# A change to a kernel

A Trainium2 kernel in raw Bass. Each change is traced through the code before it is run; then its result is given, and at the end why.

## The inputs

From the reference program:

~~~python
kernel_name = 'mk_macaron_d1_jaxref_r8_473f1d'
~~~

The reference program's inputs, by name, type and shape:

~~~text
L0_attn_x: float32 [8, 512, 128]
L0_attn_Wq: float32 [128, 1024]
L0_attn_Wk: float32 [128, 1024]
L0_attn_Wv: float32 [128, 1024]
L0_attn_Wb: float32 [128, 8]
L0_attn_Wa: float32 [128, 8]
L0_attn_Wo: float32 [1024, 128]
L0_attn_ln1_w: float32 [128]
L0_attn_ln1_b: float32 [128]
L0_attn_ln2_w: float32 [128]
L0_attn_ln2_b: float32 [128]
L0_attn_W1: float32 [128, 512]
L0_attn_b1: float32 [512]
L0_attn_W2: float32 [512, 128]
L0_attn_b2: float32 [128]
L0_ffn_w1_w: float32 [512, 128]
L0_ffn_w1_s: float32 [512]
L0_ffn_w2_w: float32 [512, 128]
L0_ffn_w2_s: float32 [512]
L0_ffn_h1_w: float32 [512, 512]
L0_ffn_h1_s: float32 [512]
L0_ffn_h2_w: float32 [512, 512]
L0_ffn_h2_s: float32 [512]
L0_ffn_w3_w: float32 [128, 512]
L0_ffn_w3_s: float32 [128]
~~~

## The kernel

This version passes the check below. Parts that the changes do not touch are left out, as marked.

~~~python
from contextlib import ExitStack
import concourse.bass as bass
from concourse import mybir
B, T, D, H, HID = 8, 512, 128, 8, 512
C = 128
NC = T // C
U = NC * H
KB = HID // 128
BS = 32
NBLK = C // BS
EPS_LN, EPS_L2 = 1e-5, 1e-6
NEG = -1e30
# ... lines 13 to 15 left out
def build_program(nc, d):
# ... lines 17 to 19 left out
    with ctx:
        def sb(name, shape, dt=f32):
            return ctx.enter_context(nc.sbuf_tensor(name, shape, dt))
        def sem(name):
            return ctx.enter_context(nc.semaphore(name))
# ... lines 25 to 35 left out
        s1, s2, sh1, sh2, b1 = (cols[:, 4 * i:4 * i + 4] for i in range(5))
        ln1w, ln1b, ln2w, ln2b = (cols[:, 20 + i:21 + i] for i in range(4))
# ... lines 38 to 58 stand in the diff
        hid = [t[:, :].rearrange("p (k n) -> p k n", k=KB) for t in big]
        own, other = {"f1": hid[1], "f2": hid[0]}, {"f1": hid[0], "f2": hid[1]}
        qk = [t[:, :].rearrange("p (s h n) -> p s h n", s=2, h=H) for t in big]
        mid = sb("mid", [128, H * 128])
        sg = mid[:, :].rearrange("p (s n) -> p s n", s=2)
        qT = mid[:, :].rearrange("p (h n) -> p h n", h=H)
        oT = qT
        V = sb("V", [128, U, 128])
        KD = sb("KD", [128, U, 128])
        KT = sb("KT", [128, U, 128])
        QET = sb("QET", [128, U, 128])
        R = sb("R", [128, U, 128])
        MT = sb("MT", [128, U, 128])
        TB = sb("TB", [128, U, 64])
# ... lines 73 to 76 left out
        absz = sb("absz", [128, NC * 2 * H])
        ez = sb("ez", [128, NC * 2 * H])
# ... lines 79 to 86 stand in the diff
        kds = sb("kds", [128, U])
        eg = sb("eg", [128, U])
        egn = sb("egn", [128, U])
        egC = sb("egC", [128, U])
# ... lines 91 to 96 left out
        bank = [ctx.enter_context(nc.psum_tensor(f"bank{i}", [128, 512], f32)) for i in range(8)]
        def heads(bk):
# ... lines 99 to 104 stand in the diff
        ld_h = sem("ld_h")
        ld_a = sem("ld_a")
        c_mem = sem("c_mem")
        c_pool = sem("c_pool")
        c_dve = sem("c_dve")
        st_out = sem("st_out")
        class Site:
            def __init__(self, n, steps=1):
                self.steps = steps
                self.stats, self.aggr, self.var = sem(n + "_stats"), sem(n + "_aggr"), sem(n + "_var")
                self.sq, self.newton, self.rows = sem(n + "_sq"), sem(n + "_newton"), sem(n + "_rows")
# ... lines 116 to 118 left out
        ln_f = {"f1": Site("lnf1", RSQRT_STEPS), "f2": Site("lnf2", RSQRT_STEPS)}
        ln_m, ln_n0, ln_n1 = Site("lnm"), Site("lnn0"), Site("lnn1")
        def ffn_sems(n):
            names = ("tr", "xT", "gate", "silu", "hid", "l2", "g2", "l3", "g3", "l4", "sc", "res")
            return {k: sem(f"{n}_{k}") for k in names}
        F = {"f1": ffn_sems("f1"), "f2": ffn_sems("f2")}
        ld_x1 = sem("ld_x1")
# ... lines 126 to 134 stand in the diff
        p_unit, p_kd, p_qe = sem("p_unit"), sem("p_kd"), sem("p_qe")
        p_tr, p_trc = sem("p_tr"), sem("p_trc")
        p_kq, p_am = sem("p_kq"), sem("p_am")
        b_out, b_in = sem("b_out"), sem("b_in")
        b_init, b_prod, b_R = sem("b_init"), sem("b_prod"), sem("b_R")
        b_Tout, b_Rout = sem("b_Tout"), sem("b_Rout")
        b_TB, b_Rin = sem("b_TB"), sem("b_Rin")
        j_full, j_dve, j_act = sem("j_full"), sem("j_dve"), sem("j_act")
        s_ks, s_rhs = sem("s_ks"), sem("s_rhs")
        s_w, s_wc = sem("s_w"), sem("s_wc")
        s_up, s_S = sem("s_up"), sem("s_S")
        s_o, s_oc = sem("s_o"), sem("s_oc")
        s_y, s_xa = sem("s_y"), sem("s_xa")
        m_tr, m_xT, m_up, m_gelu, m_down = (sem("m_" + k) for k in ("tr", "xT", "up", "gelu", "down"))
        m_xab, m_xab2, m_x2 = sem("m_xab"), sem("m_xab2"), sem("m_x2")
        JOINS = [("p32", (0, 0)), ("p32", (1, 0)), ("p32", (0, 1)), ("p32", (1, 1)),
# ... lines 151 to 153 left out
        def join_result(n):
            kind, part = JOINS[n]
            bk = bank[6 + n % 2]
            if kind in ("p64", "r64"):
                u = slice(8 * part, 8 * part + 8)
                src = bk[:, :].rearrange("p (u n) -> p u n", u=8)
# ... lines 160 to 163 left out
            src = bk[:, :].rearrange("p (u n) -> p u n", u=16)
# ... lines 165 to 169 left out
        def _(sp):
            def rows_of(x, b):
                return x[bass.ds(b, 1), :, :].rearrange("o (c p) n -> p (o c) n", p=128)
            def load_xin(b):
                if not isinstance(b, int) or b > 0:
                    sp.wait_ge(F["f1"]["tr"], b)
                sp.dma_start(xin[:, :, :], rows_of(d["x"], b)).then_inc(ld_x, 16)
            def load_x1(b):
                if not isinstance(b, int) or b > 0:
                    sp.wait_ge(x1_moved, b)
                sp.dma_start(x1[:, :, :], rows_of(d["x"], b)).then_inc(ld_x1, 16)
            load_xin(0)
            for dst, src in ((cols[:, :], d["cols"]), (w1[:, :], d["w1T"]), (w2[:, :], d["w2T"])):
                sp.dma_start(dst, src).then_inc(ld_w, 16)
            for dst, src in ((h1[:, :, :], d["h1T"].rearrange("(k p) n -> p k n", p=128)),
# ... lines 185 to 188 left out
                sp.dma_start(dst, src).then_inc(ld_h, 16)
            load_x1(0)
            for dst, src in ((wba[:, 0:H], d["Wb"]), (wba[:, H:], d["Wa"]),
# ... lines 192 to 195 left out
                sp.dma_start(dst, src).then_inc(ld_a, 16)
            def P(b):
                for c in range(NC):
                    sp.wait_ge(p_am, b * 16 + 4 * c + 3)
                    for p in range(NBLK):
                        r = slice(BS * p, BS * p + BS)
                        sp.dma_start(blocks_out[p, H * c:H * c + H, :, :].rearrange("u j i -> j u i"),
                                     R[r, H * c:H * c + H, r]).then_inc(b_out, 16)
                sp.wait_ge(b_out, b * 256 + 256)
                sp.dma_start(blkA[:, :], blocks_out.rearrange("p u j i -> (p u) (j i)")).then_inc(b_in, 16)
            def back(b):
                sp.wait_ge(b_prod, b * 2 * (BS - 1) + 2 * (BS - 1))
                sp.dma_start(t_back.rearrange("p u i c -> (p u) (i c)"), blkT[:, :]).then_inc(b_Tout, 16)
                sp.wait_ge(b_R, b + 1)
                sp.dma_start(r_back.rearrange("p u c i -> (p u) (c i)"), blkA[:, :]).then_inc(b_Rout, 16)
                sp.wait_ge(b_Tout, b * 16 + 16)
                for p, col in ((0, 0), (2, 0), (1, BS)):
                    sp.dma_start(TB[BS * p:BS * p + BS, :, col:col + BS],
                                 t_back[p, :, :, :].rearrange("u i c -> i u c")).then_inc(b_TB, 16)
                sp.wait_ge(b_Rout, b * 16 + 16)
# ... lines 216 to 249 stand in the diff
                                   ).then_inc(p_norm, 1)
            def scaled(b, c):
                u = slice(H * c, H * c + H)
# ... lines 253 to 265 stand in the diff
                pool.wait_ge(b_init, b * 2 + 2)
                pool.wait_ge(b_in, b * 16 + 16)
                steps = 2 * (BS - 1)
                for j in range(BS - 1):
# ... lines 270 to 273 left out
                    pool.tensor_tensor(prod, A3[:, j, j + 1:].unsqueeze(2).to_broadcast([128, n, m]),
                                       T3[:, j:j + 1, 0:m].to_broadcast([128, n, m]), ALU.mult).then_inc(b_prod, 1)
                    pool.wait_ge(b_prod, b * steps + 2 * j + 1)
                    pool.tensor_tensor(T3[:, j + 1:, 0:m], T3[:, j + 1:, 0:m], prod, ALU.subtract).then_inc(b_prod, 1)
                pool.wait_ge(b_prod, b * steps + steps)
                pool.tensor_tensor(A3, T3.rearrange("q i c -> q c i"),
                                   ones[:, :].unsqueeze(2).to_broadcast([128, BS, BS]), ALU.mult).then_inc(b_R, 1)
            def M(b):
                pool.wait_ge(s_xa, b * NC + NC)
                pool.wait_ge(x1_moved, b + 1)
                pool.tensor_tensor(x1m[:, :, :], xa[:, :, :], x1m[:, :, :], ALU.add).then_inc(m_xab, 1)
                pool.wait_ge(m_xab, b + 1)
                pool.tensor_tensor(x1m[:, :, :], x1m[:, :, :],
                                   b2row[:, :].unsqueeze(1).to_broadcast([128, NC, D]), ALU.add).then_inc(m_xab2, 1)
            def inverse(s, b):
                pool.wait_ge(s.var, b + 1)
                pool.tensor_tensor(s.rs[:, :], s.ve[:, :], mhalf[:, :].to_broadcast([128, NC]), ALU.pow
# ... lines 291 to 296 stand in the diff
                norms(b, 1), scaled(b, 1)
                if with_m:
                    inverse(ln_m, b - 1)
                for c in range(2, NC):
                    norms(b, c), scaled(b, c)
                invert(b)
# ... lines 303 to 311 stand in the diff
            def rsqrt(done, b, x, y, ta, tb):
                n = b * RSQRT_STEPS
                dve.tensor_scalar(ta.bitcast(i32), x.bitcast(i32), 1, None, ALU.arith_shift_right).then_inc(done, 1)
                dve.wait_ge(done, n + 1)
                dve.tensor_scalar(y.bitcast(i32), ta.bitcast(i32), -1, 0x5F3759DF, ALU.mult, ALU.add).then_inc(done, 1)
                for i in range(3):
                    dve.wait_ge(done, n + 3 * i + 2)
                    dve.tensor_tensor(ta, y, y, ALU.mult).then_inc(done, 1)
# ... lines 320 to 325 left out
            def moments(s, b, x):
# ... lines 327 to 332 left out
                dve.tensor_tensor(s.tb[:, :], s.st[:, :, 2], s.st[:, :, 5], ALU.add).then_inc(s.aggr, 1)
# ... lines 334 to 336 left out
                dve.scalar_tensor_tensor(out=s.ta[:, :], in0=s.ta[:, :], scalar=0.25, in1=s.ta[:, :],
                                         op0=ALU.mult, op1=ALU.mult).then_inc(s.sq, 1)
                dve.wait_ge(s.sq, b + 1)
                dve.tensor_tensor(s.ve[:, :], s.ve[:, :], s.ta[:, :], ALU.add).then_inc(s.var, 1)
            def normed(s, b, x, out):
# ... lines 342 to 345 left out
                last.then_inc(s.rows, 1)
# ... lines 347 to 364 left out
            def gating(n, b, blocks):
                f = F[n]
                for o in blocks:
                    dve.wait_ge(f["gate"], b * 2 * KB + 2 * o + 2)
                    dve.wait_ge(f["silu"], b * KB + o + 1)
                    dve.scalar_tensor_tensor(out=own[n][:, o, :], in0=bank[1 + 2 * (o % 2)][:, :], scalar=s2[:, o:o + 1],
                                             in1=sg[:, o % 2, :], op0=ALU.mult, op1=ALU.mult).then_inc(f["hid"], 1)
            def result(n, b, x):
                f = F[n]
                dve.wait_ge(f["l4"], b + 1)
                dve.tensor_tensor(xn[:, :, :], heads(bank[4]), s3row[:, :].unsqueeze(1).to_broadcast([128, NC, D]),
                                  ALU.mult).then_inc(f["sc"], 1)
                dve.wait_ge(f["sc"], b + 1)
                dve.tensor_tensor(x[:, :, :], xn[:, :, :], x[:, :, :], ALU.add).then_inc(f["res"], 1)
# ... lines 379 to 381 left out
            def N0(b):
                dve.wait_ge(F["f1"]["res"], b + 1)
                layernorm(ln_n0, b, x1, n0)
            def N1(b):
                dve.wait_ge(ln_n0.rows, b + 1)
                layernorm(ln_n1, b, n0, xn1)
            def gates(b):
                dve.wait_ge(n_logit, b + 1)
                z = bank[2][:, 0:NC * 2 * H]
                dve.tensor_scalar(lz[:, :], z, -1.0, None, ALU.mult).then_inc(n_abs, 1)
# ... lines 392 to 395 left out
                l4 = lz[:, :].rearrange("p (c s h) -> p c s h", c=NC, s=2)
                for s, dst in ((0, lgb), (1, lga)):
# ... lines 398 to 410 stand in the diff
                    dve.wait_ge(b_Tout, b * 16)
                dve.memset(blkT[:, :], 0.0).then_inc(b_init, 1)
                dve.wait_ge(b_init, b * 2 + 1)
                dve.memset(blkT[:, 0:BS * BS:BS + 1], 1.0).then_inc(b_init, 1)
                dve.wait_ge(n_bias, b + 1)
                dve.tensor_tensor(kdl[:, :], biasj[:, :], gn[:, U:2 * U], ALU.add).then_inc(p_kdl, 1)
                dve.wait_ge(p_gexp, b + 1)
                dve.tensor_scalar(egn[:, :], eg[:, :], -1.0, None, ALU.mult).then_inc(p_egn, 1)
            def squares(b, c):
# ... lines 420 to 425 left out
                dve.tensor_tensor(bsq[:, :, :], bst[:, :, 1::3], bst[:, :, 1::3], ALU.mult).then_inc(p_ss1, 1)
                dve.wait_ge(p_ss1, k + 1)
                dve.scalar_tensor_tensor(out=bss[:, :, :], in0=bsq[:, :, :], scalar=64.0, in1=bst[:, :, 2::3],
                                         op0=ALU.mult, op1=ALU.add).then_inc(p_ss2, 1)
                dve.wait_ge(p_ss2, k + 1)
                dve.scalar_tensor_tensor(out=ssq[:, :], in0=bss[:, :, 0], scalar=EPS_L2, in1=bss[:, :, 1],
                                         op0=ALU.add, op1=ALU.add).then_inc(p_ssq, 1)
            def unit(b, c):
                dve.wait_ge(p_norm, b * NC + c + 1)
                flat = qk[c % 2].rearrange("p s h n -> p (s h) n")
# ... lines 436 to 442 stand in the diff
                    dve.tensor_tensor(R[:, u, :], heads(bank[6]), MT[:, u, :], ALU.mult).then_inc(p_am, 1)
                    dve.wait_ge(p_kq, b * 16 + 4 * c + 2 * g + 2)
                    dve.tensor_tensor(MT[:, u, :], heads(bank[7]), MT[:, u, :], ALU.mult).then_inc(p_am, 1)
            def P(b, with_m, with_f1):
                for c in range(1, NC):
                    squares(b, c), decayed(b, c - 1), unit(b, c)
                    if c == 1 and with_m:
                        M_moments(b - 1)
                    if c == 2 and with_m:
                        M_normed(b - 1)
                if with_f1:
                    LN_F1(b + 1)
                decayed(b, NC - 1)
            def M_result(b):
# ... lines 457 to 460 left out
                dve.tensor_tensor(x2[:, :, :], heads(bank[4]), x1m[:, :, :], ALU.add).then_inc(m_x2, 1)
# ... lines 462 to 466 left out
            def joined(b, n):
                src, dst, factor = join_result(n)
                dve.wait_ge(j_full, b * NJ + n + 1)
                dve.tensor_scalar(dst, src, factor, None, ALU.mult).then_inc(j_dve, 1)
# ... lines 471 to 473 left out
            def S(b, with_next):
                if with_next:
                    gates(b + 1)
                for c in range(NC):
# ... lines 478 to 486 left out
                    if c < NC - 1:
                        for g in range(2):
                            dve.wait_ge(s_up, b * 6 + 2 * c + g + 1)
                            if c == 0:
                                dve.tensor_copy(state[:, 4 * g:4 * g + 4, :], heads(bank[6 + g])).then_inc(s_S, 1)
                            else:
                                for h in range(4):
                                    hh = 4 * g + h
# ... lines 495 to 501 left out
                    if with_next and c == 0:
# ... lines 503 to 505 left out
                        dve.wait_ge(x1_moved, b + 1)
                    dve.tensor_tensor(xa[:, c, :], bank[4][:, 0:D], xa[:, c, :], ALU.add).then_inc(s_xa, 1)
# ... lines 508 to 520 stand in the diff
            with dve.Fori(1, B - 1) as t:
                P(t, True, True)
                gating("f1", t + 1, (0, 1)), M_result(t - 1), gating("f1", t + 1, (2, 3)), move(t), LN_F2(t - 1)
                gating("f2", t - 1, (0, 1)), F1_result(t + 1), gating("f2", t - 1, (2, 3))
                N0(t + 1), joined(t, 0)
                dve.wait_ge(ln_n0.rows, t + 2)
                moments(ln_n1, t + 1, n0), joined(t, 2), normed(ln_n1, t + 1, n0, xn1), J(t, 4)
                result("f2", t - 1, x2), S(t, True)
            P(B - 1, True, False), M_result(B - 2), move(B - 1), LN_F2(B - 2)
            gating("f2", B - 2, ALL), result("f2", B - 2, x2), J(B - 1, 0), S(B - 1, False)
            M_moments(B - 1), M_normed(B - 1), M_result(B - 1), LN_F2(B - 1), gating("f2", B - 1, ALL), result("f2", B - 1, x2)
        @block.scalar
        def _(act):
            def input_T(n, b):
                act.wait_ge(F[n]["tr"], b + 1)
# ... lines 536 to 541 stand in the diff
                        act.wait_ge(f["hid"], b * KB + o - 1)
                    act.activation(sg[:, o % 2, :], bank[2 * (o % 2)][:, :], ACT.Silu, scale=s1[:, o:o + 1]
# ... lines 544 to 562 left out
            def joined(b, n):
                src, dst, factor = join_result(n)
                act.wait_ge(j_full, b * NJ + n + 1)
                act.activation(dst, src, ACT.Copy, scale=factor).then_inc(j_act, 1)
            def N_T(b):
                act.wait_ge(n_tr, b + 1)
                act.activation(nT[:, :], bank[0][:, :], ACT.Identity, scale=ln1w, bias=ln1b).then_inc(n_nT, 1)
            def F2(b, with_join, with_n):
                silus_F("f2", b)
                for s in range(FFN_SLOTS):
                    if s == 3:
                        gelus2("f2", b, 0)
                    if s == 7:
                        gelus2("f2", b, 1)
                    if s == 11:
                        gelus3("f2", b, 0)
                    if s == 15:
                        gelus3("f2", b, 1)
                    n = s - (FFN_SLOTS - NJ)
                    if with_join and n >= 0 and n % 2 == 1:
                        joined(b + 1, n)
                    if s == 15 and with_n:
                        N_T(b + 2)
            def N_logs(b):
                act.wait_ge(n_abs, b * 2 + 2)
# ... lines 588 to 600 stand in the diff
                if not isinstance(b, int) or b > 0:
                    act.wait_ge(s_S, b * 6)
                act.activation(eg[:, :], gn[:, 0:U], ACT.Exp)
                act.activation(egC[:, :], gn[:, U:2 * U], ACT.Exp).then_inc(p_gexp, 1)
                act.wait_ge(p_kdl, b + 1)
                act.activation(kds[:, :], kdl[:, :], ACT.Exp).then_inc(p_kds, 1)
# ... lines 607 to 622 stand in the diff
                for i in range(4):
# ... lines 624 to 642 stand in the diff
            def M(b):
                for o in range(KB):
                    act.wait_ge(m_up, b * KB + o + 1)
                    act.activation(hid[0][:, o, :], bank[o][:, :], ACT.Gelu, bias=b1[:, o:o + 1]).then_inc(m_gelu, 1)
            def S(b, with_next):
                for c in range(NC):
                    for g in range(2):
                        u = slice(H * c + 4 * g, H * c + 4 * g + 4)
                        act.wait_ge(s_w, b * 8 + 2 * c + g + 1)
# ... lines 652 to 673 stand in the diff
                joined(0, n)
# ... lines 675 to 681 stand in the diff
            M_input(B - 1), M(B - 1), input_T("f2", B - 1), F2(B - 1, False, False)
        @block.tensor
        def _(pe):
            def transposes(rows, done):
                for c in range(NC):
                    last = pe.transpose(bank[0][:, 128 * c:128 * c + 128], rows[:, c, :], ident[:, :])
# ... lines 688 to 701 left out
            def input_T(n, b):
                pe.wait_ge(ln_f[n].rows, b + 1)
                transposes(xn if n == "f2" else xin, F[n]["tr"])
# ... lines 705 to 714 left out
            def slot(n, b, s):
                f, part, k = F[n], s // KB, s % KB
# ... lines 717 to 729 left out
            def F1(b, with_m, with_f2):
                if with_m:
                    pe.wait_ge(m_gelu, (b - 2) * KB + KB)
                layer1("f1", b, (0, 1))
# ... lines 734 to 740 stand in the diff
                if with_m:
                    pe.wait_ge(m_x2, b - 1)
                for s in range(FFN_SLOTS):
                    if s == 3 * KB and with_f2:
                        input_T("f2", b - 2)
                    if s == 4 * KB and with_f2:
                        layer1("f2", b - 2, (0,))
                        pe.wait_ge(F["f1"]["g3"], b * KB + KB)
                        layer1("f2", b - 2, (1,))
                    slot("f1", b, s)
            def F2(b, started, with_join, with_n):
                layer1("f2", b, (2, 3) if started else ALL)
                for s in range(FFN_SLOTS):
                    if s == 0 and started:
                        pe.wait_ge(F["f1"]["sc"], b + 3)
                    n = s - (FFN_SLOTS - NJ)
                    if with_join and n >= 0:
                        join_waits(b + 1, n)
                    slot("f2", b, s)
                    if with_join and n >= 0:
                        join(b + 1, n)
                    if s == 4 * KB - 1 and with_n:
                        N_T(b + 2)
            def N_T(b):
                pe.wait_ge(ln_n1.rows, b + 1)
                transposes(xn1, n_tr)
            def N_logits(b):
                pe.wait_ge(n_nT, b + 1)
                for c in range(NC):
                    last = pe.matmul(bank[2][:, 16 * c:16 * c + 16], nT[:, 128 * c:128 * c + 128], wba[:, :],
# ... lines 771 to 792 stand in the diff
                    pe.wait_ge(p_silu, b * 6 * NC + n - 1)
                if n >= 8:
                    pe.wait_ge(p_silu, b * 6 * NC + n - 3)
                bk = bank[6 + n % 2] if n < 4 else bank[n % 4]
# ... lines 797 to 812 stand in the diff
                k = 4 * c + 2 * g + s
                if k < 2:
# ... lines 815 to 821 stand in the diff
                                     start=True, stop=True)
                last.then_inc(p_kq, 1)
            def P(b, with_m, with_f1):
                if isinstance(b, int) and b == 0:
                    pe.wait_ge(F["f1"]["sc"], 1)
                else:
# ... lines 828 to 834 stand in the diff
                    if c == NC - 1 and with_m:
                        M_up(b - 1)
                    turn(b, c, 0), turn(b, c, 1)
                    if c < NC - 1:
                        proj(b, c + 1, 4)
                    turn(b, c, 2)
# ... lines 841 to 847 stand in the diff
                    if c == NC - 1 and with_f1:
                        if with_m:
                            pe.wait_ge(m_gelu, (b - 1) * KB + 1)
# ... lines 851 to 857 stand in the diff
            def M_T(b):
                pe.wait_ge(ln_m.rows, b + 1)
                transposes(xa, m_tr)
            def M_up(b):
                pe.wait_ge(m_xT, b + 1)
                if not (isinstance(b, int) and b == B - 1):
# ... lines 864 to 880 left out
            def join(b, n):
                kind, part = JOINS[n]
                bk = bank[6 + n % 2]
# ... lines 884 to 909 left out
            def S(b, with_next):
                if isinstance(b, int) and b == 0:
                    pe.wait_ge(F["f1"]["sc"], 2)
                else:
# ... lines 914 to 925 stand in the diff
                                u = H * c + 4 * g + h
                                last = pe.matmul(heads(bank[2 + g])[:, h, :], KT[:, u, :], state[:, 4 * g + h, :],
                                                 start=True, stop=True)
                            last.then_inc(s_ks, 1)
                    for g in range(2):
                        if c > 0:
                            for h in range(4):
                                pe.matmul(heads(bank[g])[:, h, :], state[:, 4 * g + h, :], QET[:, H * c + 4 * g + h, :],
                                          start=(h == 0), stop=False, skip_group_check=True)
# ... lines 935 to 937 left out
                        for h in range(4):
# ... lines 939 to 946 stand in the diff
                            for h in range(4):
                                u = H * c + 4 * g + h
                                last = pe.matmul(heads(bank[6 + g])[:, h, :], KD[:, u, :], V[:, u, :], start=True, stop=True)
                            last.then_inc(s_up, 1)
                        elif with_next:
# ... lines 952 to 957 left out
                        last.then_inc(s_o, 1)
                    for g in range(2):
                        if with_next and c == 0 and g == 1:
                            N_sums(b + 1)
                        pe.wait_ge(s_oc, b * 8 + 2 * c + g + 1)
                        for h in range(4):
# ... lines 964 to 990 stand in the diff
            M_T(B - 1), M_up(B - 1)
            pe.wait_ge(s_xa, B * NC)
            M_down(B - 1)
            input_T("f2", B - 1), F2(B - 1, False, False, False)
# ... lines 995 to 1019 left out
~~~

## The check

Each version is built for the chip and then run in the instruction-level simulator with its race detector on. The run must end, and the outputs must be finite and agree with the reference within bounds. A version can fail by a data race, a semaphore race, a deadlock, NaN or inf, wrong values, a read of memory that it has not written, or a refusal by the build. The simulator fills memory that was never written with NaN and refuses most reads of bytes that still belong to an earlier tile.

## Change 1, to the kernel above

~~~diff
--- before.py
+++ after.py
@@ -38,21 +38,19 @@
         s3row = sb("s3row", [128, D])
         b2row = sb("b2row", [128, D])
         ident = sb("ident", [128, 128])
-        identb = sb("identb", [128, 128], bf16)
         triu = sb("triu", [128, 128])
-        triur = sb("triur", [128, 128], f32r)
         ones = sb("ones", [128, 1])
-        maskb = sb("maskb", [128, 128], bf16)
+        maskf = sb("maskf", [128, 128])
         xin = sb("xin", [128, NC, D])
         x1 = sb("x1", [128, NC, D])
         x1m = sb("x1m", [128, NC, D])
         x2 = sb("x2", [128, NC, D])
         n0 = sb("n0", [128, NC, D])
         xa = sb("xa", [128, NC, D])
-        rows_or_qe = sb("rows_or_qe", [128, 2 * T])
-        xn = rows_or_qe[:, 0:T].rearrange("p (c n) -> p c n", c=NC)
-        xn1 = rows_or_qe[:, T:].rearrange("p (c n) -> p c n", c=NC)
-        qe = rows_or_qe[:, :].rearrange("p (h n) -> p h n", h=H)
+        rows_or_g = sb("rows_or_g", [128, 2 * T])
+        xn = rows_or_g[:, 0:T].rearrange("p (c n) -> p c n", c=NC)
+        xn1 = rows_or_g[:, T:].rearrange("p (c n) -> p c n", c=NC)
+        glast = rows_or_g[:, :].rearrange("p (h n) -> p h n", h=H)
         xT = sb("xT", [128, T])
         nT = sb("nT", [128, T])
         big = [sb("big0", [128, 2 * H * 128]), sb("big1", [128, 2 * H * 128])]
@@ -79,8 +77,7 @@
         lz = sb("lz", [128, NC * 2 * H])
         lgb = sb("lgb", [128, U])
         lga = sb("lga", [128, U])
-        lah = sb("lah", [128, U], f32r)
-        lal = sb("lal", [128, U], f32r)
+        gT = sb("gT", [U, C])
         gn = sb("gn", [128, 2 * U])
         biasj = sb("biasj", [128, U])
         kdl = sb("kdl", [128, U])
@@ -99,6 +96,7 @@
             return bk[:, :].rearrange("p (h n) -> p h n", h=4)
         blocks_out = nc.dram_tensor("blocks_out", [NBLK, U, BS, BS], f32).ap()
         t_back = nc.dram_tensor("t_back", [NBLK, U, BS, BS], f32).ap()
+        g_rows = nc.dram_tensor("g_rows", [U, C], f32).ap()
         r_back = nc.dram_tensor("r_back", [NBLK, U, BS, BS], f32).ap()
         ld_x = sem("ld_x")
         ld_w = sem("ld_w")
@@ -126,9 +124,10 @@
         x1_moved = sem("x1_moved")
         n_tr, n_nT, n_logit = sem("n_tr"), sem("n_nT"), sem("n_logit")
         n_abs, n_exp, n_ln, n_lg = (sem("n_" + k) for k in ("abs", "exp", "ln", "lg"))
-        n_hi, n_lo, n_g, n_gn, n_bias = (sem("n_" + k) for k in ("hi", "lo", "g", "gn", "bias"))
+        n_g, n_gn, n_gT, n_bias = (sem("n_" + k) for k in ("g", "gn", "gT", "bias"))
+        g_out, g_in = sem("g_out"), [sem(f"g_in{c}") for c in range(NC)]
         p_gexp, p_kdl, p_kds, p_egn = (sem("p_" + k) for k in ("gexp", "kdl", "kds", "egn"))
-        d_sum, d_exp = sem("d_sum"), sem("d_exp")
+        d_eg, d_mask, d_exp = sem("d_eg"), sem("d_mask"), sem("d_exp")
         p_proj, p_silu = sem("p_proj"), sem("p_silu")
         p_bst, p_ss1, p_ss2, p_ssq = (sem("p_" + k) for k in ("bst", "ss1", "ss2", "ssq"))
         p_norm = sem("p_norm")
@@ -216,34 +215,51 @@
                 for p in range(NBLK):
                     r = slice(BS * p, BS * p + BS)
                     sp.dma_start(R[r, :, r], r_back[p, :, :, :].rearrange("u c i -> c u i")).then_inc(b_Rin, 16)
+            def rows(b, seen):
+                sp.wait_ge(n_gT, b + 1)
+                sp.dma_start(g_rows, gT[:, :]).then_inc(g_out, 16)
+                sp.wait_ge(g_out, b * 16 + 16)
+                for c in (NC - 1, 0, 1, 2):
+                    part = g_rows[H * c:H * c + H, :].rearrange("h i -> (h i)").partition_broadcast(128)
+                    if c == NC - 1:
+                        sp.dma_start(rows_or_g[:, :], part).then_inc(g_in[c], 16)
+                    else:
+                        if seen:
+                            sp.wait_ge(s_oc, b * 8 - 8 + 2 * c + 2)
+                        sp.dma_start(MT[:, H * c:H * c + H, :].rearrange("p h i -> p (h i)"), part).then_inc(g_in[c], 16)
             def store(b):
                 sp.wait_ge(F["f2"]["res"], b + 1)
                 sp.dma_start(rows_of(d["out"], b), x2[:, :, :]).then_inc(st_out, 16)
-            load_xin(1)
-            P(0), load_x1(1), load_xin(2), back(0)
+            load_xin(1), rows(0, False)
+            P(0), load_x1(1), load_xin(2), back(0), rows(1, True)
             with sp.Fori(1, B - 2) as t:
-                P(t), load_x1(t + 1), load_xin(t + 2), back(t), store(t - 1)
-            P(B - 2), load_x1(B - 1), back(B - 2), store(B - 3)
+                P(t), load_x1(t + 1), load_xin(t + 2), back(t), store(t - 1), rows(t + 1, True)
+            P(B - 2), load_x1(B - 1), back(B - 2), store(B - 3), rows(B - 1, True)
             P(B - 1), back(B - 1), store(B - 2), store(B - 1)
             sp.wait_ge(st_out, B * 16)
         @block.gpsimd
         def _(pool):
             pool.memset(ident[:, :], 0.0)
             pool.memset(triu[:, :], 1.0)
-            pool.memset(identb[:, :], 0.0)
-            pool.memset(maskb[:, :], 0.0).then_inc(c_mem, 1)
+            pool.memset(maskf[:, :], 0.0).then_inc(c_mem, 1)
             pool.memset(ones[:, :], 1.0)
             pool.memset(mhalf[:, :], -0.5)
             pool.memset(TB[:, :, :], 0.0)
             pool.wait_ge(c_mem, 1)
             pool.affine_select(out=ident[:, :], in_=ident[:, :], compare_op=ALU.not_equal, fill=1.0,
                                base=0, pattern=[[-1, 128]], channel_multiplier=1)
-            pool.affine_select(out=identb[:, :], in_=identb[:, :], compare_op=ALU.not_equal, fill=1.0,
-                               base=0, pattern=[[-1, 128]], channel_multiplier=1)
             pool.affine_select(out=triu[:, :], in_=triu[:, :], compare_op=ALU.is_ge, fill=0.0,
                                base=0, pattern=[[1, 128]], channel_multiplier=-1)
-            pool.affine_select(out=maskb[:, :], in_=maskb[:, :], compare_op=ALU.is_ge, fill=NEG,
+            pool.affine_select(out=maskf[:, :], in_=maskf[:, :], compare_op=ALU.is_ge, fill=NEG,
                                base=0, pattern=[[1, 128]], channel_multiplier=-1).then_inc(c_pool, 1)
+            def mask(b, c):
+                u = slice(H * c, H * c + H)
+                if c < NC - 1:
+                    pool.wait_ge(d_eg, b * NC + c + 1)
+                else:
+                    pool.wait_ge(g_in[c], b * 16 + 16)
+                pool.tensor_tensor(MT[:, u, :], MT[:, u, :] if c < NC - 1 else glast,
+                                   maskf[:, :].unsqueeze(1).to_broadcast([128, H, 128]), ALU.add).then_inc(d_mask, 1)
             def norms(b, c):
                 pool.wait_ge(p_ssq, b * NC + c + 1)
                 pool.tensor_tensor(rnorm[:, :], ssq[:, :], mhalf[:, :].to_broadcast([128, 2 * H]), ALU.pow
@@ -253,13 +269,10 @@
                 pool.wait_ge(p_unit, b * NC + c + 1)
                 if c == 0:
                     pool.wait_ge(p_kds, b + 1)
-                    pool.wait_ge(p_gexp, b + 1)
                 pool.tensor_tensor(KD[:, u, :], qk[c % 2][:, 1, :, :],
                                    kds[:, u].unsqueeze(2).to_broadcast([128, H, 128]), ALU.mult).then_inc(p_kd, 1)
-                if c > 0:
-                    pool.wait_ge(p_tr, b * 6 * NC + 6 * c)
-                pool.tensor_tensor(qe[:, :, :], qk[c % 2][:, 0, :, :],
-                                   eg[:, u].unsqueeze(2).to_broadcast([128, H, 128]), ALU.mult).then_inc(p_qe, 1)
+                pool.wait_ge(p_trc, b * 4 * NC + 4 * c + 4)
+                pool.tensor_tensor(QET[:, u, :], qT, QET[:, u, :], ALU.mult).then_inc(p_qe, 1)
             A3 = blkA[:, :].rearrange("q (j i) -> q j i", j=BS)
             T3 = blkT[:, :].rearrange("q (i c) -> q i c", i=BS)
             def invert(b):
@@ -291,6 +304,9 @@
                                    ).then_inc(s.newton, 1)
             def P(b, with_m):
                 norms(b, 0)
+                if not with_m:
+                    mask(b, 0), mask(b, 1)
+                mask(b, 2), mask(b, 3)
                 if with_m:
                     M(b - 1)
                 scaled(b, 0)
@@ -303,9 +319,10 @@
             def N(b):
                 inverse(ln_n0, b), inverse(ln_n1, b)
             pool.wait_ge(ld_h, 5 * 16)
-            N(0), P(0, False), N(1)
+            pool.wait_ge(c_pool, 1)
+            N(0), P(0, False), N(1), mask(1, 0), mask(1, 1)
             with pool.Fori(1, B - 1) as t:
-                P(t, True), N(t + 1)
+                P(t, True), N(t + 1), mask(t + 1, 0), mask(t + 1, 1)
             P(B - 1, True), M(B - 1), inverse(ln_m, B - 1)
         @block.vector
         def _(dve):
@@ -398,13 +415,13 @@
                     last = dve.scalar_tensor_tensor(out=dst[:, :].rearrange("p (c h) -> p c h", c=NC), in0=z4[:, :, s, :],
                                                     scalar=0.0, in1=l4[:, :, s, :], op0=ALU.min, op1=ALU.subtract)
                 last.then_inc(n_lg, 1)
-                dve.wait_ge(n_lg, b + 1)
-                dve.tensor_copy(lah[:, :], lga[:, :]).then_inc(n_hi, 1)
-                dve.wait_ge(n_hi, b + 1)
-                dve.tensor_tensor(lal[:, :], lga[:, :], lah[:, :].bitcast(f32), ALU.subtract).then_inc(n_lo, 1)
             def cumulated(b):
                 dve.wait_ge(n_g, b + 1)
+                if not isinstance(b, int) or b > 0:
+                    dve.wait_ge(g_out, b * 16)
+                dve.tensor_copy(gT[:, :], bank[2][0:U, 4 * U:4 * U + C]).then_inc(n_gT, 1)
                 dve.tensor_copy(gn[:, :], bank[2][:, 2 * U:4 * U]).then_inc(n_gn, 1)
+                dve.wait_ge(n_lg, b + 1)
                 dve.tensor_tensor(biasj[:, :], lgb[:, :], bank[2][:, 2 * U:3 * U], ALU.subtract).then_inc(n_bias, 1)
             def vectors(b):
                 if not isinstance(b, int) or b > 0:
@@ -436,7 +453,7 @@
                 dve.tensor_tensor(flat, flat, rnorm[:, :].unsqueeze(2).to_broadcast([128, 2 * H, 128]), ALU.mult
                                   ).then_inc(p_unit, 1)
             def decayed(b, c):
-                dve.wait_ge(d_exp, b * 8 + 2 * c + 2)
+                dve.wait_ge(d_exp, b * NC + c + 1)
                 for g in range(2):
                     u = slice(H * c + 4 * g, H * c + 4 * g + 4)
                     dve.wait_ge(p_kq, b * 16 + 4 * c + 2 * g + 1)
@@ -508,13 +525,11 @@
                 if with_next:
                     vectors(b + 1), unit(b + 1, 0)
             LN_F1(0)
-            dve.wait_ge(c_pool, 1)
-            dve.tensor_copy(triur[:, :], triu[:, :]).then_inc(c_dve, 1)
             dve.wait_ge(ld_w, 3 * 16)
             gating("f1", 0, ALL)
             dve.wait_ge(ld_h, 5 * 16)
             dve.tensor_scalar(s3row[:, :], s3row[:, :], 0.5, None, ALU.mult).then_inc(c_dve, 1)
-            dve.wait_ge(c_dve, 2)
+            dve.wait_ge(c_dve, 1)
             F1_result(0), N0(0), N1(0), gates(0), squares(0, 0), cumulated(0)
             unit(0, 0), vectors(0), P(0, False, True), move(0)
             gating("f1", 1, ALL), F1_result(1), N0(1), N1(1), J(0, 0), S(0, True)
@@ -536,6 +551,8 @@
                 act.activation(xT[:, :], bank[0][:, :], ACT.Copy).then_inc(F[n]["xT"], 1)
             def silus_F(n, b):
                 f = F[n]
+                if n == "f1" and (not isinstance(b, int) or b > 0):
+                    act.wait_ge(p_qe, b * NC)
                 for o in range(KB):
                     act.wait_ge(f["gate"], b * 2 * KB + 2 * o + 1)
                     if o >= 2:
@@ -588,13 +605,19 @@
                 act.activation(ez[:, :], absz[:, :], ACT.Exp, scale=-1.0).then_inc(n_exp, 1)
                 act.wait_ge(n_exp, b + 1)
                 act.activation(lz[:, :], ez[:, :], ACT.Ln, bias=1.0).then_inc(n_ln, 1)
-            def decays(b, q):
-                if q == 0:
+            def growth(b, c):
+                u = slice(H * c, H * c + H)
+                act.wait_ge(g_in[c], b * 16 + 16)
+                if c == NC - 1 and (not isinstance(b, int) or b > 0):
+                    act.wait_ge(s_o, b * 8)
+                act.activation(QET[:, u, :], MT[:, u, :] if c < NC - 1 else glast, ACT.Exp).then_inc(d_eg, 1)
+            def decays(b, c):
+                if c == 0:
                     act.wait_ge(n_bias, b + 1)
-                act.wait_ge(d_sum, b * 8 + q + 1)
-                for h in range(4):
-                    u = 4 * q + h
-                    last = act.activation(MT[:, u, :], heads(bank[2 + q % 2])[:, h, :], ACT.Exp, bias=biasj[:, u:u + 1])
+                act.wait_ge(d_mask, b * NC + c + 1)
+                for h in range(H):
+                    u = H * c + h
+                    last = act.activation(MT[:, u, :], MT[:, u, :], ACT.Exp, bias=biasj[:, u:u + 1])
                 last.then_inc(d_exp, 1)
             def exps(b):
                 act.wait_ge(n_gn, b + 1)
@@ -607,16 +630,20 @@
             def silu(b, c, i):
                 n = 6 * c + i
                 bk = bank[6 + n % 2] if n < 4 else bank[n % 4]
+                if c >= 2 and i == 2:
+                    act.wait_ge(p_kd, b * NC + c - 1)
                 act.wait_ge(p_proj, b * 6 * NC + n + 1)
                 dst = (qk[c % 2][:, i // 2, 4 * (i % 2):4 * (i % 2) + 4, :] if i < 4
                        else V[:, H * c + 4 * (i - 4):H * c + 4 * (i - 4) + 4, :])
                 act.activation(dst, heads(bk), ACT.Silu).then_inc(p_silu, 1)
             def copy_T(b, c, i):
-                n = 6 * c + i
+                n = 4 * c + i
                 g = slice(4 * (i % 2), 4 * (i % 2) + 4)
                 gu = slice(H * c + 4 * (i % 2), H * c + 4 * (i % 2) + 4)
-                act.wait_ge(p_tr, b * 6 * NC + n + 1)
-                act.activation((KT[:, gu, :], qT[:, g, :], QET[:, gu, :])[i // 2], heads(bank[4 + n % 2]), ACT.Copy
+                act.wait_ge(p_tr, b * 4 * NC + n + 1)
+                if i == 2 and c > 0:
+                    act.wait_ge(p_qe, b * NC + c)
+                act.activation((KT[:, gu, :], qT[:, g, :])[i // 2], heads(bank[4 + n % 2]), ACT.Copy
                                ).then_inc(p_trc, 1)
             def P(b, with_m, with_f1):
                 silu(b, 0, 4), silu(b, 0, 5)
@@ -624,19 +651,21 @@
                     silu(b, 1, i)
                 for c in range(NC - 1):
                     copy_T(b, c, 0), copy_T(b, c, 1), silu(b, c + 1, 4), copy_T(b, c, 2), silu(b, c + 1, 5)
-                    copy_T(b, c, 3), copy_T(b, c, 4)
+                    copy_T(b, c, 3)
                     if c == NC - 2 and with_m:
                         M_input(b - 1)
-                    copy_T(b, c, 5)
+                    if c == NC - 2:
+                        growth(b, NC - 1), decays(b, NC - 1)
                     if c < NC - 2:
                         for i in range(4):
                             silu(b, c + 2, i)
                 if with_m:
+                    act.wait_ge(p_kd, b * NC + NC - 1)
                     M(b - 1)
-                for i in range(6):
-                    if i == 5 and with_f1:
-                        input_T("f1", b + 1)
+                for i in range(4):
                     copy_T(b, NC - 1, i)
+                if with_f1:
+                    input_T("f1", b + 1)
             def M_input(b):
                 act.wait_ge(m_tr, b + 1)
                 act.activation(xT[:, :], bank[0][:, :], ACT.Identity, scale=ln2w, bias=ln2b).then_inc(m_xT, 1)
@@ -652,22 +681,26 @@
                         act.activation(V[:, u, :], heads(bank[4 + g]), ACT.Copy).then_inc(s_wc, 1)
                     if with_next and c == 0:
                         N_logs(b + 1)
-                    if with_next and c > 0:
-                        decays(b + 1, 2 * c - 2), decays(b + 1, 2 * c - 1)
+                    if with_next and c > 1:
+                        decays(b + 1, c - 2)
                     for g in range(2):
                         if with_next and c == NC - 1:
                             silu(b + 1, 0, 2 * g), silu(b + 1, 0, 2 * g + 1)
                         act.wait_ge(s_o, b * 8 + 2 * c + g + 1)
                         act.activation(oT[:, 4 * g:4 * g + 4, :], heads(bank[g]), ACT.Copy).then_inc(s_oc, 1)
+                    if with_next and c > 0:
+                        growth(b + 1, c - 1)
                 if with_next:
-                    decays(b + 1, 6), decays(b + 1, 7), exps(b + 1)
+                    exps(b + 1), decays(b + 1, 2)
             act.wait_ge(ld_w, 3 * 16)
             input_T("f1", 0), F1(0, False), N_T(0), N_logs(0)
             for i in range(4):
                 silu(0, 0, i)
-            for q in range(8):
-                decays(0, q)
             exps(0)
+            for c in range(NC - 1):
+                growth(0, c)
+            for c in range(NC - 1):
+                decays(0, c)
             P(0, False, True), F1(1, False)
             N_T(1)
             for n in range(1, NJ, 2):
@@ -675,7 +708,9 @@
             S(0, True)
             with act.Fori(1, B - 1) as t:
                 P(t, True, True), F1(t + 1, True), F2(t - 1, True, True), S(t, True)
-            P(B - 1, True, False), input_T("f2", B - 2), F2(B - 2, False, False)
+            P(B - 1, True, False), input_T("f2", B - 2)
+            act.wait_ge(p_qe, B * NC)
+            F2(B - 2, False, False)
             for n in range(1, NJ, 2):
                 joined(B - 1, n)
             S(B - 1, False)
@@ -734,7 +769,7 @@
                 if isinstance(b, int) and b == 0:
                     pe.wait_ge(ld_h, 5 * 16)
                 if not isinstance(b, int) or b > 0:
-                    pe.wait_ge(p_trc, b * 6 * NC)
+                    pe.wait_ge(p_trc, b * 4 * NC)
                 if with_m:
                     M_down(b - 2)
                 layer1("f1", b, (2, 3))
@@ -771,22 +806,10 @@
                                      start=True, stop=True)
                 last.then_inc(n_logit, 1)
             def N_sums(b):
-                pe.wait_ge(n_lo, b + 1)
+                pe.wait_ge(n_lg, b + 1)
                 pe.matmul(bank[2][:, 2 * U:3 * U], triu[:, :], lga[:, :], start=True, stop=True)
-                pe.matmul(bank[2][:, 3 * U:4 * U], ones[:, :].to_broadcast([128, 128]), lga[:, :], start=True, stop=True
-                          ).then_inc(n_g, 1)
-            def decay(b, q):
-                if q >= 2:
-                    pe.wait_ge(d_exp, b * 8 + q - 1)
-                bk = bank[2 + q % 2]
-                pe.matmul(bk[:, :], identb[:, :], maskb[:, :].unsqueeze(1).to_broadcast([128, 4, 128]),
-                          start=True, stop=False, skip_group_check=True)
-                for h in range(4):
-                    u = 4 * q + h
-                    for part in (lah, lal):
-                        last = pe.matmul(heads(bk)[:, h, :], part[:, u:u + 1].to_broadcast([128, 128]), triur[:, :],
-                                         start=False, stop=(part is lal and h == 3), skip_group_check=True)
-                last.then_inc(d_sum, 1)
+                pe.matmul(bank[2][:, 3 * U:4 * U], ones[:, :].to_broadcast([128, 128]), lga[:, :], start=True, stop=True)
+                pe.matmul(bank[2][0:U, 4 * U:4 * U + C], lga[:, :], triu[:, :], start=True, stop=True).then_inc(n_g, 1)
             def proj(b, c, i):
                 n = 6 * c + i
                 if 2 <= n < 4:
@@ -797,16 +820,14 @@
                 pe.matmul(bk[:, :], nT[:, 128 * c:128 * c + 128], wqkv[:, i // 2, 512 * (i % 2):512 * (i % 2) + 512],
                           start=True, stop=True).then_inc(p_proj, 1)
             def turn(b, c, i):
-                n = 6 * c + i
+                n = 4 * c + i
                 if i == 0:
                     pe.wait_ge(p_unit, b * NC + c + 1)
-                if i == 4:
-                    pe.wait_ge(p_qe, b * NC + c + 1)
                 if n >= 2:
-                    pe.wait_ge(p_trc, b * 6 * NC + n - 1)
+                    pe.wait_ge(p_trc, b * 4 * NC + n - 1)
                 for h in range(4):
                     hh = 4 * (i % 2) + h
-                    src = (qk[c % 2][:, 1, hh, :], qk[c % 2][:, 0, hh, :], qe[:, hh, :])[i // 2]
+                    src = qk[c % 2][:, 1 - i // 2, hh, :]
                     last = pe.transpose(bank[4 + n % 2][:, 128 * h:128 * h + 128], src, ident[:, :])
                 last.then_inc(p_tr, 1)
             def products(b, c, g, s):
@@ -815,7 +836,7 @@
                     pe.wait_ge(p_silu, b * 6 * NC + 4)
                 else:
                     pe.wait_ge(p_am, b * 16 + k - 1)
-                pe.wait_ge(p_trc, b * 6 * NC + 6 * c + 1 + g + 2 * s)
+                pe.wait_ge(p_trc, b * 4 * NC + 4 * c + 1 + g + 2 * s)
                 for h in range(4):
                     u = H * c + 4 * g + h
                     last = pe.matmul(heads(bank[6 + s])[:, h, :], KT[:, u, :], (KT[:, u, :], qT[:, 4 * g + h, :])[s],
@@ -828,7 +849,6 @@
                     pe.wait_ge(s_oc, b * 8)
                     pe.wait_ge(s_xa, b * NC)
                 proj(b, 0, 4), proj(b, 0, 5)
-                pe.wait_ge(d_exp, b * 8 + 8)
                 for i in range(4):
                     proj(b, 1, i)
                 for c in range(NC):
@@ -841,7 +861,7 @@
                     if c < NC - 1:
                         proj(b, c + 1, 5)
                     turn(b, c, 3)
-                    products(b, c, 0, 0), turn(b, c, 4), products(b, c, 0, 1)
+                    products(b, c, 0, 0), products(b, c, 0, 1)
                     if c == NC - 2 and with_m:
                         pe.wait_ge(p_silu, b * 6 * NC + 6 * NC - 3)
                         M_T(b - 1)
@@ -851,7 +871,7 @@
                         else:
                             pe.wait_ge(p_silu, b * 6 * NC + 6 * NC)
                         input_T("f1", b + 1)
-                    turn(b, c, 5), products(b, c, 1, 0), products(b, c, 1, 1)
+                    products(b, c, 1, 0), products(b, c, 1, 1)
                     if c < NC - 2:
                         for i in range(4):
                             proj(b, c + 2, i)
@@ -914,12 +934,11 @@
                     pe.wait_ge(F["f2"]["sc"], b)
                 pe.wait_ge(j_dve, b * (NJ // 2) + NJ // 2)
                 pe.wait_ge(j_act, b * (NJ // 2) + NJ // 2)
+                pe.wait_ge(p_qe, b * NC + NC)
                 for c in range(NC):
                     if c > 0:
                         if with_next and c == 1:
                             pe.wait_ge(n_bias, b + 2)
-                        if with_next and c > 1:
-                            pe.wait_ge(d_exp, (b + 1) * 8 + 2 * c - 2)
                         for g in range(2):
                             pe.wait_ge(s_S, b * 6 + 2 * (c - 1) + g + 1)
                             for h in range(4):
@@ -939,8 +958,6 @@
                             u = H * c + 4 * g + h
                             last = pe.matmul(heads(bank[4 + g])[:, h, :], R[:, u, :], V[:, u, :], start=True, stop=True)
                         last.then_inc(s_w, 1)
-                    if with_next and c > 0:
-                        decay(b + 1, 2 * c - 2), decay(b + 1, 2 * c - 1)
                     for g in range(2):
                         if c < NC - 1:
                             pe.wait_ge(s_wc, b * 8 + 2 * c + g + 1)
@@ -964,27 +981,22 @@
                             hh = 4 * g + h
                             last = pe.matmul(bank[4][:, 0:D], oT[:, hh, :], wo[:, hh, :], start=(hh == 0), stop=(hh == H - 1))
                     last.then_inc(s_y, 1)
-                if with_next:
-                    decay(b + 1, 6), decay(b + 1, 7)
             pe.wait_ge(c_pool, 1)
             input_T("f1", 0)
             pe.wait_ge(ld_w, 3 * 16)
             F1(0, False, False)
             pe.wait_ge(ld_a, 8 * 16)
-            pe.wait_ge(c_dve, 1)
             N_T(0), N_logits(0)
             for i in range(4):
                 proj(0, 0, i)
             N_sums(0)
             pe.wait_ge(n_bias, 1)
-            for q in range(8):
-                decay(0, q)
             P(0, False, True), F1(1, False, False)
             N_T(1), N_logits(1), J(0), S(0, True)
             with pe.Fori(1, B - 1) as t:
                 P(t, True, True), F1(t + 1, True, True), F2(t - 1, True, True, True), N_logits(t + 1), S(t, True)
             P(B - 1, True, False)
-            pe.wait_ge(p_trc, B * 6 * NC)
+            pe.wait_ge(p_trc, B * 4 * NC)
             M_down(B - 2)
             input_T("f2", B - 2), F2(B - 2, False, False, False), J(B - 1), S(B - 1, False)
             pe.wait_ge(s_oc, B * 8)
~~~

### Trace

1. Hunks in order.
- Constants: `identb`, `triur`, `maskb` go; fp32 `maskf` comes. `rows_or_qe` becomes `rows_or_g`; `glast` views all of it, over `xn` and `xn1`.
- `lah`, `lal` go; `gT` [32,128] comes. DRAM `g_rows` comes.
- Semaphores: `n_hi`, `n_lo`, `d_sum` go; `n_gT`, `g_out`, `g_in[0..3]`, `d_eg`, `d_mask` come.
- SP: `rows(b, seen)`, called for b=0..7.
- Pool: `mask`; `scaled` now forms `QET` from `qT` and waits on `p_trc`.
- DVE: `cumulated` copies `gT`; `decayed` waits `d_exp` in units of NC.
- ACT: `growth`, new `decays`, 4 copies per chunk, new `p_kd`/`p_qe` waits, `input_T("f1")` later.
- PE: `decay` goes, `N_sums` gains a third matmul, `turn` has 4 parts, `S` waits `p_qe`.

2. Space and semaphore count. Per partition, 256+512+256+128+128 = 1280 bytes leave, and 512+512 = 1024 enter. Net is 256 bytes less. Semaphores rise by 5; the printed declarations come to roughly 130, below the 256 on the core, of which some are reserved.

3. Are the operands of `pe.matmul(bank[2][0:U, 4 * U:4 * U + C], lga, triu)` legal and right? Output is [32,128] in columns 128..255 of bank 2, fp32. It equals the sum over j of lga[j,u]·triu[j,i]. `triu` keeps i>=j, so row u is the cumulated g along i. The sums beside it use columns 64..127. Each has `start=True`, so cleared bits harm nothing, since none accumulates. DVE reads it from partition 0 into `gT`. Closed.

4. Values. Decay was mask + g_i, exponentiated with bias `lgb - g_j`. Now `MT` holds broadcast g_i, `mask` adds 0 or -1e30, and `decays` applies Exp with `biasj`. Same expression; masked entries give 0. `QET` is `qT` times exp(g_i) along the free axis, equal to the transpose of q scaled by `eg` per row. Closed.

5. Is `MT[c]`, c<3, overwritten while PE still reads it? `rows(b)` waits `s_oc >= b*8-8+2c+2`. For b=1, c=0 that is 2, both `oT` copies of chunk 0 of batch 0, each after `s_o`. PE has then read `MT` of that chunk. b=7, c=2 waits 54, right too. Closed.

6. Chunk 3 has no such wait: `mask(b,3)` waits only for `g_in[3]`, whose DMA starts early in S(b-1). Can it write `MT[24:32]` while PE reads heads 28..31? Pool runs `mask(b, 2), mask(b, 3)` in order. `mask(b,2)` waits `d_eg >= 4b+3`, from `growth(b,2)`. ACT issues that at c=3, after waiting `s_o` for both g. Closed by program order in `P` on Pool.

7. `rows_or_g` has three owners. Before the DMA: `xn1` was read by `N_T`, which leads through `n_tr`, `n_nT`, `n_logit`, `n_lg`, `n_g` to `n_gT`. `xn` was last used by `result`, before `cumulated` on DVE, and in the loop SP also passed `store(t-1)`. After it: the next writer in the loop is `LN_F2(t-1)`, after `P(t)`; for batch 0 it is `F1_result(1)`. Both follow `decayed(b, 3)`, whose `d_exp >= 4b+4` comes from `decays(b,3)`. ACT issued that after `growth(b,3)` and after waiting `d_mask >= 4b+4`. Both readers of `glast` are finished. `LN_F1(b+1)` sits before `decayed(b,3)`, but the f1 transposes take `xin`. Its body is left out; nothing printed puts it on `xn`. Closed.

8. `g_rows` and `gT` reuse. SP waits `g_out` before reading back. `cumulated(b)` waits `g_out >= 16b`. The next write to `g_rows` follows `n_gT`, needing `N_logs(b+1)` on ACT, which comes after all four growths of batch b, each having waited its full `g_in[c]`. One DMA per batch per semaphore, so no two in flight share one, as the Trainium skill's DMA page advises. Closed.

9. `QET` order. `growth(b+1,c-1)` comes after ACT waited `s_o` of chunk c, later than PE's read of chunk c-1. Chunk 3 waits `s_o >= 8b`. Pool's product waits `p_trc >= 16b+4c+4`; those copies are issued after the growth of that chunk (chunk 3's in the c=2 trip). ScalarE is strict FIFO by the skill's tensor page. PE's `S` waits `p_qe >= 4b+4`. Closed.

10. `qT` and `mid`. `copy_T(b,c,2)` for c>0 waits `p_qe >= 4b+c`, so Pool has read the former chunk. PE's products of chunk c-1 precede `turn(c,2)`. `sg` shares `mid`: `silus_F("f1", b)` waits `4b`; batch 1 waits 4, which P(0) supplies. The epilogue waits `B * NC` = 32. `oT` is covered by PE's `p_qe` wait.

11. `qk` reuse now that `turn` no longer awaits `p_qe`. `silu(b,2,2)` waits `p_kd >= 4b+1`, chunk 0's KD. The q half is read only by transposes, already copied. `M` on ACT writes `hid[0]`, the memory of chunk 2, after `p_kd >= 4b+3`. `hid[1]`, chunk 3, is written by gating behind the f1 silus, behind `p_qe`. Closed.

12. PSUM after removing the `d_exp` waits. `proj(b,1,0..1)` writes banks 2 and 3. Batch 0 has `n_bias` waited, and `biasj` is the last DVE read of bank 2. Later batches wait `s_oc` and `s_xa`, after the final `s_w`, behind the right-hand sides read from banks 2,3. Banks 4,5: `turn` n waits `p_trc` n-1, i.e. copy n-2. At c=1, `S` waits `n_bias`. `F1` and the tail wait 16 per batch. Products (g,s) wait 4c+1+g+2s: (1,1) gives 4c+4, right.

13. Deadlock at start. ACT's `exps(0)` needs `n_gn` and `p_kdl`; DVE raises `n_gn` in `cumulated(0)` and reaches `p_kdl` through `unit(0,0)`, needing only `norms(0,0)`, ahead of the masks. SP `rows(0)` needs `n_gT`=1, before P(0). ACT growths 0..2, Pool masks 0..3, ACT decays 0..2: no cycle. Pool then waits `p_trc` 4, given by ACT in P(0).

14. Deadlock in a middle trip, t=3. SP reaches `rows(4)` after `back(3)` and `store(2)`, both done before S(3) ends. ACT at c=1 issues `growth(4,0)`; its data needs `s_oc` of chunk 0. Pool `mask(4,0)`, then ACT c=2 `decays(4,0)`, `growth(4,1)`; c=3 `decays(4,1)`, `growth(4,2)`. `decays(4,2)` needs Pool to pass `norms(4,0)`, whose silus ACT issued earlier; the call of `squares(4,0)` inside `S` is left out. In P, `M_input` precedes `growth(b,3)`; PE's `M_T` needs only `decayed` of chunk 1, `p_silu` and `ln_m.rows`. `inverse(ln_m)` follows `scaled(b,1)`, which needs only chunk 1 copies. `M` waits `p_kd` 4b+3, served since chunk 2's copies precede. No cycle.

15. Constants. `maskf` is finished before `c_pool`, which Pool waits itself. PE waits `c_pool` before `triu`. `c_dve` now has one increment, and DVE waits 1. The removed PE wait guarded only `triur` among printed uses.

16. Weighing. The riskiest new access is Pool's write of `MT` chunk 3 with no direct `s_o` wait; it closes through `mask(b, 2)` and `d_eg`. The overlay of `glast` on `xn` closes through `d_exp`. No fault follows from the printed lines; the remaining risk is in omitted lines and deep cross-engine ordering. The forecast is a pass.

Verdict before the run: it passes the check (chance of passing: 85 in 100).

### Result

The version passed the check. It also gave the right result on a Trainium2 chip.

## Why change 1 passed

A near version failed with a data race:

~~~text
RaceCondition: Single-core race (core 0)
WRITE(mid) without proper synchronization with prior op READ(mid) which is Pool instruction #620, but this WRITE is only synchronized with Pool instructions through #618.
Prior Instruction I-900 :  PL TensorTensor wait:S[p_trc]>=128 out=[dt.float32@QET_set+3072:[[4096, 128], [1, 1024]]] in=[dt.float32@mid_set:[[1024, 128], [1, 1024]], dt.float32@QET_set+3072:[[4096, 128], [1, 1024]]] op=AluOpType.mult  update:S[p_qe]++1
[cut]
~~~

From that version to this one:

~~~diff
--- before.py
+++ after.py
@@ -709,5 +709,7 @@
             with act.Fori(1, B - 1) as t:
                 P(t, True, True), F1(t + 1, True), F2(t - 1, True, True), S(t, True)
-            P(B - 1, True, False), input_T("f2", B - 2), F2(B - 2, False, False)
+            P(B - 1, True, False), input_T("f2", B - 2)
+            act.wait_ge(p_qe, B * NC)
+            F2(B - 2, False, False)
             for n in range(1, NJ, 2):
                 joined(B - 1, n)
~~~

The easiest place to break is `mid`, shared by `qT`, `sg` and `oT`. After the change Pool reads `qT` in `pool.tensor_tensor(QET[:, u, :], qT, QET[:, u, :], ALU.mult)`, so any later writer of `mid` must be ordered after that read, here through a wait for `p_qe` on ACT or on PE.

`silus_F` waits only when `n == "f1"`. In the loop `F1(t + 1, True)` precedes `F2(t - 1, True, True)`, so its wait for `p_qe` at `(t + 1) * NC` covers both. In the epilogue no `F1` comes between `P(B - 1, True, False)` and `F2(B - 2, False, False)`. There `act.wait_ge(p_qe, B * NC)`, which is 32, keeps it right. PE's `p_trc` wait of 128 shows that the copies ended, not that Pool has read them.

The near version lacks only that line. Its message gives the prior read: the Pool multiply that waits `S[p_trc]>=128`, with `QET_set+3072`, which is batch 7, chunk 3 (24 units of 128). The write is unnamed; likely it is the first Silu into `sg` in `F2(B - 2, False, False)`. The ordering rule comes from the message and, for engines as independent streams, from the Trainium skill's architecture page. The near version on a chip: not run.

The trace in hindsight. The forecast was right. Step 10 decided it: 4b for f1 and 32 in the epilogue, though step 16 ranked `MT` chunk 3 as riskier.

Step 11, "read only by transposes", is false: `unit` reads both halves through `flat`, and the transposes wait for `p_unit`.
Step 14, "needs only `decayed` of chunk 1, `p_silu` and `ln_m.rows`", is false: `turn(b, 2, 0)` stands earlier on PE and waits `p_unit` at 4b+3. Also "needs only chunk 1 copies": `scaled(b, 1)` waits `p_unit` at 4b+2 too.

Steps 7 and 14 leaned on left-out lines of `LN_F1` and of `S`; the pass settles both in the simulator.

To carry over. When a new engine starts reading a shared buffer, check every later writer of each alias against that reader's own semaphore, including the epilogue, where a call whose wait covered another writer in the loop may be absent.
